# A change to a kernel

A Trainium2 kernel in Tile. Each change is traced through the code before it is run; then its result is given, and at the end why.

## The inputs

From the reference program:

~~~python
kernel_name = 'mk_seq_preln_d2_jaxref_r4_2d83eb'
~~~

The reference program's inputs, by name, type and shape:

~~~text
L0_attn_x: float32 [2, 1024, 512]
L0_attn_Wq: float32 [16, 512, 32]
L0_attn_bq: float32 [16, 32]
L0_attn_Wk: float32 [16, 512, 32]
L0_attn_bk: float32 [16, 32]
L0_attn_Wv: float32 [16, 512, 32]
L0_attn_bv: float32 [16, 32]
L0_attn_Wo: float32 [512, 512]
L0_attn_bo: float32 [512]
L0_ffn_gate_w: float32 [32, 512]
L0_ffn_w_gate_proj: float32 [32, 192, 512]
L0_ffn_w_up_proj: float32 [32, 192, 512]
L0_ffn_w_down_proj: float32 [32, 512, 192]
L1_attn_w_in: float32 [2048, 512]
L1_attn_w_param: float32 [2064, 512]
L1_attn_w_out: float32 [512, 1024]
L1_ffn_lut: float32 [16]
L1_ffn_gate_idx: int32 [1376, 512]
L1_ffn_up_idx: int32 [1376, 512]
L1_ffn_down_idx: int32 [512, 1376]
~~~

## The kernel

This version passes the check below. Parts that the changes do not touch are left out, as marked.

~~~python
from contextlib import ExitStack
from itertools import chain, islice
import concourse.bass as bass
import concourse.tile as tile
from concourse import mybir
from concourse._compat import with_exitstack
F32 = mybir.dt.float32
I32 = mybir.dt.int32
I16 = mybir.dt.int16
U32 = mybir.dt.uint32
BF16 = mybir.dt.bfloat16
AF = mybir.ActivationFunctionType
ALU = mybir.AluOpType
AX = mybir.AxisListType
PSUM = bass.MemoryType.PSUM
DRAM = bass.MemoryType.DRAM
P = 128
B, T, D = 2, 1024, 512
NT = B * T
NBLK = NT // P
NCC = D // P
LN_EPS = 1e-5
F32_MIN = -3.4028234663852886e38
H, DH = 16, 32
NG = H // 4
TBLK = T // P
E, I, TOPK = 32, 192, 8
NPAIR = E // 2
NHC = 2 * I // P
TT = 512
NTT = NT // TT
CAPB = 5
LASTB = 96
# ... lines 34 to 40 stand in the diff
NHP = SH // 2
NCH = 8
ST = 128
NST = T // ST
NSEQ = ST // 64
SCH = ST // CT
FI, NLUT = 1376, 16
NFC = (FI + P - 1) // P
FTAIL = FI - (NFC - 1) * P
def _moments(nc, g, x_sb, blk, mv):
    stats = g["small"].tile([P, 6], F32, tag="ln_st", name="ln_st")
# ... lines 52 to 55 left out
    mv = g["small"].tile([P, n, 2], F32, tag="ln_mv", name="ln_mv")
    for i, blk in enumerate(blocks):
        _moments(nc, g, x_sb, blk, mv[:, i, :])
    rstd = g["small"].tile([P, n], F32, tag="ln_rs", name="ln_rs")
# ... lines 60 to 71 left out
        nc.tensor.transpose(pt[:, cc, :], xn[:, cc * P : (cc + 1) * P], g["ident"])
    nc.scalar.copy(xnT[:, :, blk * P : (blk + 1) * P], pt)
def _layer_norm(nc, g, x_sb, blocks, xnT, pool, psum, tag):
    norms = _norms(nc, g, x_sb, blocks)
    nc.vector.reciprocal(norms[1], norms[1])
    for i, blk in enumerate(blocks):
        xn = _normed(nc, x_sb, i, blk, norms, pool, ("ln_xn", D))
        _turn(nc, g, xn, blk, xnT, psum, tag)
# ... lines 80 to 89 stand in the diff
        self.wr = pool.tile([P, NCC, E], F32, tag="wr", name="wr")
        wr = a["wr"].rearrange("(q f) c e -> c f q e", f=Q)
        for c in range(NCC):
            nc.scalar.dma_start(out=self.wr[c * Q : (c + 1) * Q], in_=wr[c])
        self.ones = pool.tile([P, P], F32, tag="ones", name="ones")
        nc.gpsimd.memset(self.ones, 1.0)
        self.before = pool.tile([P, P], F32, tag="before", name="before")
        nc.gpsimd.affine_select(
# ... lines 98 to 105 stand in the diff
            channel_multiplier=1,
        )
        self.first = pool.tile([P, E], I32, tag="first", name="first")
        nc.gpsimd.iota(self.first, pattern=[[CAP, E]], base=1, channel_multiplier=0)
        self.last = pool.tile([P, E], I32, tag="last", name="last")
        nc.gpsimd.iota(self.last, pattern=[[CAP, E]], base=CAP, channel_multiplier=0)
        self.room = pool.tile([P, E], F32, tag="room", name="room")
# ... lines 113 to 130 left out
    def route(self, blocks, wk, row_of, bank, apart=False):
        tc, g, x_sb = self.tc, self.g, self.x_sb
        nc = tc.nc
        n = len(blocks)
        b0 = blocks[0]
        behind = b0 >= TBLK
        mv = g["small"].tile([P, n, 2], F32, tag="ln_mv", name="ln_mv")
        for i, blk in enumerate(blocks):
# ... lines 139 to 149 stand in the diff
        nc.vector.reciprocal(rstd, rstd)
        xr = []
        logits = wk.tile([P, n, E], F32, tag="logits", name="logits")
        for i, blk in enumerate(blocks):
            row = row_of(blk)
            xr.append(row)
            nc.vector.tensor_scalar(
# ... lines 157 to 163 stand in the diff
            pt = bank("t", [P, NCC, P])
            for cc in range(NCC):
                nc.tensor.transpose(pt[:, cc, :], row[:, cc * P : (cc + 1) * P], g["ident"])
            xT.append(wk.tile([P, NCC, P], F32, tag="rt_xT", name="rt_xT", bufs=n))
# ... lines 168 to 178 left out
        left = wk.tile([P, n, E], F32, tag="left", name="left")
# ... lines 180 to 185 left out
        chosen = wk.tile([P, n, E], F32, tag="chosen", name="chosen")
# ... lines 187 to 211 left out
        slot = wk.tile([P, n, TOPK], F32, tag="slot", name="slot")
        for i in range(n):
            nc.vector.max(slot[:, i, :], key[:, i, :])
        idx = self.pool.tile([P, n, TOPK], U32, tag="idx", name="idx", bufs=3)
# ... lines 216 to 220 left out
        ex = wk.tile([P, n, E], F32, tag="ex", name="ex")
# ... lines 222 to 226 left out
        nc.vector.tensor_tensor(ex, ex, chosen, ALU.mult)
        den = wk.tile([P, n], F32, tag="den", name="den")
        nc.vector.tensor_reduce(den, ex, AX.X, ALU.add)
# ... lines 230 to 242 stand in the diff
        return blocks, xr, idx
    def send(self, routed, places, after=None):
        tc = self.tc
        blocks, xr, idx = routed
        for k in places:
            for i, blk in enumerate(blocks):
                t = tc.nc.gpsimd.indirect_dma_start(
                    out=self.rows[:, :],
                    out_offset=bass.IndirectOffsetOnAxis(ap=idx[:, i, k : k + 1], axis=0),
                    in_=xr[i], in_offset=None,
                )
# ... lines 254 to 261 stand in the diff
                    _after(tc, t, self.mask, mybir.DependencyClass.NoSync)
                self.sent[blk // TBLK][k].append(t)
                yield
    def finish(self, bank):
# ... lines 266 to 268 left out
        most = self.pool.tile([P, 1], F32, tag="most", name="most")
        nc.vector.tensor_reduce(most, more, AX.X, ALU.max)
        nc.vector.tensor_scalar(self.over, most, 0.0, None, ALU.is_gt)
def _after(tc, later, earlier, kind=mybir.DependencyClass.Sync):
    tc.add_manual_dep(
        later.ins, earlier.ins.name, mybir.DependencyInfo(kind, mybir.DependencyReason.DATA)
# ... lines 275 to 281 stand in the diff
        dr = ctx.enter_context(tc.tile_pool(name="at_dr", bufs=2, space=DRAM))
        inner = ctx.enter_context(ExitStack())
        kv = inner.enter_context(tc.tile_pool(name="at_kv", bufs=1))
        wk = inner.enter_context(tc.tile_pool(name="at_wk", bufs=2))
        pp = inner.enter_context(tc.tile_pool(name="at_p", bufs=1))
        rp = inner.enter_context(tc.tile_pool(name="at_row", bufs=4))
        ps_s = inner.enter_context(tc.tile_pool(name="at_ps_s", bufs=4, space=PSUM))
# ... lines 289 to 300 left out
                gates.tile([P, NCC, 2 * I], F32, tag="wgu", name=n, bufs=2),
# ... lines 302 to 313 left out
        bqk = wp.tile([P, 2, NG], F32, tag="bqk", name="bqk")
        nc.scalar.dma_start(out=bqk, in_=a["bqk"])
        bqs = wp.tile([P, NG], F32, tag="bqs", name="bqs")
# ... lines 317 to 340 stand in the diff
        xnT = kv.tile([P, NCC, T], F32, tag="xnT", name="xnT")
        v = kv.tile([P, TBLK, H // 2, 3, DH], F32, tag="v", name="v")
# ... lines 343 to 441 left out
            mx = mxs[i] = g["small"].tile(
                [P, TBLK, 2, 2, 4], F32, tag="mx", name="mx", bufs=2
            )
# ... lines 445 to 491 left out
                nc.tensor.transpose(pt[:, t, :], nm[:, t, :], g["ident"])
# ... lines 493 to 499 left out
        turn = [0]
# ... lines 501 to 503 left out
            sums = dr.tile([4, 512], F32, tag="sums", name="sums")
# ... lines 505 to 511 left out
            sm = g["small"].tile([P, 16], F32, tag="sm", name="sm", bufs=2)
# ... lines 513 to 595 left out
                return rp.tile([P, ROW], F32, tag="row", name="row")
# ... lines 597 to 673 left out
        def group(i, beside, sending):
# ... lines 675 to 688 left out
            for n in range(0, len(blocks), 2):
                if n:
                    next(more, None)
                ps, e = scores(i, *blocks[n])
# ... lines 693 to 699 stand in the diff
                    next(more, None)
# ... lines 701 to 761 left out
def _look_up(tc, g, a, pool, lut, ffn_w):
    nc = tc.nc
    most = FI // 4
    pieces = []
    for src, dst in (("gidx", "wg"), ("uidx", "wu")):
        for cc in range(NCC):
            for part in range(4):
                cols = slice(part * most, (part + 1) * most)
                pieces.append((P, most, a[src][:, cc, cols], ffn_w[dst][:, cc, cols]))
    for part in range(2):
        cols = slice(part * D // 2, (part + 1) * D // 2)
        for fc in range(NFC - 1):
# ... lines 774 to 784 stand in the diff
        nc.scalar.dma_start(out=dst, in_=leaf[0])
    def merge(leaf, bits, j, k):
        nc.vector.copy_predicated(leaf[j], bits[k], leaf[j + (1 << k - 1)])
    more = pool.tile([P, NLUT // 2], F32, tag="more", name="more")
    pairs = lut.rearrange("p (j k) -> p k j", k=2)
    nc.vector.tensor_tensor(more, pairs[:, 1], pairs[:, 0], ALU.subtract)
    idx = load(*pieces[0])
    yield
    short = shorten(idx, *pieces[0])
    done = None
    for i, (n, width, src, dst) in enumerate(pieces):
        follows = pieces[i + 1] if i + 1 < len(pieces) else None
        bits, leaf = [], {}
        for k in range(4):
            bit = pool.tile([P, most], I16, tag=f"bit{k}", name="bit", bufs=1 + (k == 3))
            bits.append(bit[:n, :width])
            nc.vector.tensor_scalar(
                bits[k], short, k, 1, ALU.logical_shift_right, ALU.bitwise_and
            )
        if follows:
            idx = load(*follows)
# ... lines 806 to 812 stand in the diff
                    scale=more[:n, j : j + 1], bias=lut[:n, 2 * j : 2 * j + 1],
                )
        if done:
            merge(*done[1:], 0, 3)
# ... lines 817 to 837 left out
        done = dst, leaf, bits
# ... lines 839 to 841 left out
def _expert_gates(tc, a, loaded):
    nc = tc.nc
    HB = P // 2
    def load(e, pool, bufs):
        wgu = pool.tile([P, NCC, 2 * I], F32, tag="wgu", name="wgu", bufs=bufs)
        m, t = ((0, P), (HB, 0))[e % 2]
        for s, n in enumerate(("wg", "wu")):
            src = a[n][e // 2]
# ... lines 850 to 853 left out
            nc.sync.dma_start(
                out=wgu[:, :, 2 * P + s * HB : 2 * P + (s + 1) * HB],
                in_=src[:, :, c + t : c + t + HB],
# ... lines 857 to 864 stand in the diff
        self.load_gates, self.loaded = load_gates, loaded
        self.banks = {}
        order = [(0, 0), (1, 0), (2, 0), (0, 1), (1, 1)]
        for n in range(3, E):
# ... lines 869 to 876 stand in the diff
    def expert(self, p):
        return E - 1 - self.order[p][0]
    def of_block(self, p, j):
        return LASTB if j == CAPB - FRONTB - 1 else P
    def columns(self, p):
        return self.blocks(p) * P - self.order[p][1] * (P - LASTB)
    def blocks(self, p):
        return (FRONTB, CAPB - FRONTB)[self.order[p][1]]
    def load_rows(self, p):
        if p >= len(self.order):
            return
        tc, e, n = self.tc, self.expert(p), self.blocks(p)
# ... lines 889 to 895 stand in the diff
        r = 1 + e * CAP + back * FRONTB * P
        m = self.columns(p)
        rows = self.router.rows
        pieces = [
            (
                xg[q * Q : (q + 1) * Q, : m // Q],
                rows[r : r + m, q * P : (q + 1) * P].rearrange("(t r) d -> r t d", r=Q),
# ... lines 903 to 915 stand in the diff
                _after(tc, got, s)
            tc.declare_no_dep(
                got.ins, group="sent", keep=[s.ins for s in needed],
                reason="the others bring no row of this part",
            )
            tc.add_to_no_dep_group("read", got.ins)
        self.xg[p] = xg, mark
    def load_weights(self, n):
# ... lines 924 to 928 left out
        HB = P // 2
        nc = self.tc.nc
        wd = self.wds[n] = self.dw.tile([P, 2, D], F32, tag="wd", name="wd", bufs=4)
        src = self.a["wd"][e // 2]
        nc.sync.dma_start(out=wd[:, 0, :], in_=src[:, e % 2 * 2, :])
        tail = src[e % 2 * HB : (e % 2 + 1) * HB, 1, :]
        for r in (0, HB):
            nc.sync.dma_start(out=wd[r : r + HB, 1, :], in_=tail)
# ... lines 937 to 960 stand in the diff
            xg[:, j * NQ : j * NQ + m].rearrange("p t (c f) -> p t c f", f=Q),
        )
    def gates(self, p, m):
# ... lines 964 to 970 stand in the diff
                pg, lhsT=wgu[:, cc, m * P : (m + 1) * P], rhs=xgT[:, cc, :cols],
                start=cc == 0, stop=cc == NCC - 1,
            )
        most = (CAPB - FRONTB) * P
# ... lines 975 to 991 left out
    def down(self, p):
        if p < 0:
            return
        nc = self.tc.nc
# ... lines 996 to 1002 stand in the diff
            pieces.append((j, o, slice(0, D), HB if j else 0))
        sums = [(j, o) for j, o, _, _ in pieces]
# ... lines 1005 to 1009 left out
        for j, o, cols, _ in pieces:
# ... lines 1011 to 1014 left out
        for j, o, cols, r in pieces:
            m = self.of_block(p, j)
            c = (j - 1 if r else j) * P
            nc.tensor.matmul(
# ... lines 1019 to 1042 stand in the diff
        self.turn_block(p + 1, 0)
        yield
        self.gates(p, 1)
        self.turn_block(p + 1, 1)
# ... lines 1047 to 1052 stand in the diff
        for n in range(2):
            self.load_rows(n)
# ... lines 1055 to 1060 left out
            self.turn_block(0, j)
        yield
# ... lines 1063 to 1069 stand in the diff
                self.turn_block(p + 1, j)
            self.down(p - 1)
            yield
# ... lines 1073 to 1080 stand in the diff
            def pool(name, bufs, space=None):
                kw = {} if space is None else {"space": space}
                return ctx.enter_context(
                    tc.tile_pool(name=name, bufs=bufs, reuse_waits="tile", **kw)
                )
            self.banks = {
                "g": (pool("se_ps_g", 4, PSUM), "g", 4),
                "o": (pool("se_ps_o", 2, PSUM), "o", 2),
# ... lines 1089 to 1095 stand in the diff
                        for _ in self.router.send(routed, places, self.first):
                            pass
            for k in range(2):
                send(k)
            for p in (3, 4):
                self.load_rows(p)
            look_up = _look_up(tc, self.g, a, lk, self.g["lut"], self.ffn_w)
            next(look_up)
            for p in range(2, len(self.order)):
                n, back = self.order[p]
                for i, _ in enumerate(self.part(p)):
                    if i == 0 and (p < 4 or not back) and n + (p > 4) < TOPK:
                        send(p if p < 4 else n + 1)
# ... lines 1109 to 1122 stand in the diff
        wk = ctx.enter_context(tc.tile_pool(name="ex_wk", bufs=1))
# ... lines 1124 to 1126 left out
        dr = ctx.enter_context(tc.tile_pool(name="ex_dr", bufs=1, space=DRAM))
        wT = dr.tile([E, NT], F32, tag="wT", name="wT")
        for grp in range(NBLK // 4):
# ... lines 1130 to 1135 left out
            nc.tensor.transpose(pt, lw.rearrange("p b e -> p (b e)"), g["ident"])
            wt = wk.tile([P, P], F32, tag="wt", name="wt")
            nc.vector.tensor_copy(wt, pt)
            for j in range(4):
                t0 = (grp * 4 + j) * P
                nc.sync.dma_start(out=wT[:, t0 : t0 + P], in_=wt[j * E : (j + 1) * E, :])
        for tt in range(NTT):
# ... lines 1143 to 1149 stand in the diff
            norms = _norms(nc, g, x, blocks)
# ... lines 1151 to 1154 left out
            for pair in range(NPAIR):
                w = {}
                for n, m in (("wg", 2 * I), ("wu", 2 * I), ("wd", D)):
                    w[n] = wp.tile([P, NCC if n != "wd" else NHC, m], F32, tag=n, name=n)
                    nc.sync.dma_start(out=w[n], in_=a[n][pair])
                rw = wk.tile([P, NHC, TT], F32, tag="rw", name="rw")
# ... lines 1161 to 1182 left out
                for j, blk in enumerate(blocks):
                    po = ps_o.tile([P, D], F32, tag="o", name="po")
                    for c in range(NHC):
                        nc.tensor.matmul(
                            po, lhsT=hT[:, c, j * P : (j + 1) * P], rhs=w["wd"][:, c, :],
                            start=c == 0, stop=c == NHC - 1,
# ... lines 1189 to 1195 stand in the diff
    with ExitStack() as ctx:
        def pool(name, bufs, space=None):
            kw = {} if space is None else {"space": space}
            return ctx.enter_context(
                tc.tile_pool(name=name, bufs=bufs, reuse_waits="tile", **kw)
            )
        one = pool("ss_one", 1)
        xp = pool("ss_x", 2)
        wk = pool("ss_wk", 2)
        ps_f = pool("ss_ps_f", 2, PSUM)
        ps_t = pool("ss_ps_t", 2, PSUM)
# ... lines 1207 to 1210 left out
        nc.vector.tensor_scalar(mask, tri, 1.0, 1e30, ALU.subtract, ALU.mult)
# ... lines 1212 to 1227 stand in the diff
            rstd = g["small"].tile([P, B], F32, tag="ln_rs", name="ln_rs")
            nc.scalar.activation(rstd, mv[:, :, 1], AF.Sqrt, bias=g["eps"])
# ... lines 1230 to 1240 left out
                    nc.tensor.transpose(pt[:, cc, :], xn[:, cc * P : (cc + 1) * P], g["ident"])
# ... lines 1242 to 1265 left out
            def order(ap):
                return ap.rearrange("n (t h) -> n h t", t=CT)
            nc.vector.tensor_tensor(
                la.rearrange("n (h t) -> n h t", t=CT), order(neg), order(d), ALU.subtract
            )
# ... lines 1271 to 1277 stand in the diff
            nc.tensor.matmul(pc[:, P:], lhsT=tri, rhs=laT, start=True, stop=True)
            c = csT[st] = wk.tile([P, NROW], F32, tag="csT", name="csT", bufs=3)
            nc.vector.tensor_copy(c, pc[:, P:])
            nc.vector.tensor_copy(la, pc[:NROW, :P])
            rows = cs_rows[st] = dr.tile([B, NSEQ, NCH, P], F32, tag="cs_rows", name="cs_rows")
# ... lines 1283 to 1320 left out
        def begin(k):
            st, c = divmod(k, NCH)
            f = ft[st]
            csb = wk.tile([P, NSEQ, B, P], F32, tag="csb", name="csb", bufs=3)
            for s in range(NSEQ):
                nc.sync.dma_start(
                    out=csb[:, s], in_=cs_rows[st][:, s, c, :].partition_broadcast(P)
                )
            pt = ps_t.tile([P, 2, NSEQ, P], F32, tag="t", name="bx_ps")
            for s in range(NSEQ):
                nc.tensor.transpose(pt[:, 0, s, :], f["b"][:, s * NCH + c, :], g["ident"])
                nc.tensor.transpose(pt[:, 1, s, :], f["x"][:, s * NCH + c, :], g["ident"])
            bx = wk.tile([P, 2, NSEQ, B, SD], F32, tag="bx", name="bx")
            nc.scalar.copy(bx.rearrange("p k s b d -> p k s (b d)"), pt)
            dec = wk.tile([P, NSEQ, B, P], F32, tag="dec", name="dec")
            for s, b, r in rows_of(c):
                nc.vector.scalar_tensor_tensor(
                    dec[:, s, b], csb[:, s, b], csT[st][:, r : r + 1], mask,
                    ALU.subtract, ALU.min,
                )
            nc.scalar.activation(dec, dec, AF.Exp)
            xd = cd = ec = None
            if c < NCH - 1:
                xd = wk.tile([P, NSEQ, B, SD], F32, tag="xd", name="xd")
                for s in range(NSEQ):
                    nc.gpsimd.tensor_tensor(
                        xd[:, s], bx[:, 1, s],
                        dec[:, s, :, P - 1 : P].to_broadcast([P, B, SD]), ALU.mult,
                    )
            if c > 0:
                ec = wk.tile([P, NSEQ, P], F32, tag="ec", name="ec")
                for b in range(B):
                    half = slice(b * HB, (b + 1) * HB)
                    nc.scalar.activation(ec[half], csb[half, :, b, :], AF.Exp)
                cd = wk.tile([P, NSEQ, P], F32, tag="cd", name="cd")
                nc.gpsimd.tensor_tensor(cd, f["c"][:, c :: NCH, :], ec, ALU.mult)
            return bx, dec, xd, cd, ec
# ... lines 1358 to 1380 left out
                ps_st = ps_c.tile([P, NSEQ, SD], F32, tag="st", name="ps_st")
# ... lines 1382 to 1428 left out
        def project_out(st):
            for b in range(B):
# ... lines 1431 to 1438 left out
                r = block(st, b) * P
                nc.sync.dma_start(out=x3[r : r + P, :], in_=x)
                yield
# ... lines 1442 to 1447 stand in the diff
            for _ in range(n):
                next(of, None)
        begun = begin(0)
        wgt = weights(0, begun[1])
        for st in range(NST):
            lasts = iter(())
# ... lines 1454 to 1460 stand in the diff
            ahead = prepare(st + 2) if st + 2 < NST else iter(())
            for c in range(NCH):
                k = st * NCH + c
                more = k + 1 < NST * NCH
                if c < NCH - 1:
# ... lines 1466 to 1471 stand in the diff
                    step(ahead)
                step(feats)
# ... lines 1474 to 1481 left out
        for _ in project_out(NST - 1):
            step(lasts)
class _FeedForward:
    def __init__(self, tc, g, x3, out, big):
        self.tc, self.g, self.x3, self.out, self.big = tc, g, x3, out, big
        self.hT, self.xT = {}, {}
# ... lines 1488 to 1492 left out
        for j, blk in enumerate(blocks):
# ... lines 1494 to 1501 left out
    def unit(self, tt, fc, pool, tag):
        nc = self.tc.nc
        wg, wu, _ = self.weights
        n = self.rows(fc)
        p = [q.tile([P, TT], F32, tag=k, name="p" + k) for q, k in self.banks]
        for dst, w in zip(p, (wg, wu)):
# ... lines 1508 to 1513 left out
        nc.scalar.activation(s[:n, :], p[0][:n, :], AF.Silu)
# ... lines 1515 to 1524 stand in the diff
            if i == 0:
                self.room(0)
            nc.vector.reciprocal(norms[1], norms[1])
            for b in range(B):
                xn = _normed(nc, x, b, b, norms, wk, ("xn", D))
                _turn(nc, g, xn, 2 * i + b, self.xT[0], psum, "t")
            yield
        self.done = 0
        for fc in range(NFC):
            self.done = fc + 1
            self.unit(0, fc, wk, "xn")
            yield
    def rest(self):
        tc, g, nc = self.tc, self.g, self.tc.nc
        with ExitStack() as ctx:
            def pool(name, bufs, space=None):
                kw = {} if space is None else {"space": space}
                return ctx.enter_context(
                    tc.tile_pool(name=name, bufs=bufs, reuse_waits="tile", **kw)
                )
            wk = pool("ff_wk", 2)
            self.banks = [(pool("ff_ps_g", 2, PSUM), "g"), (pool("ff_ps_u", 2, PSUM), "u")]
            ps_o = pool("ff_ps_o", 2, PSUM)
            ps_t = pool("ff_ps_t", 2, PSUM)
            wd = self.weights[2]
            def rows_of(tt):
                x = wk.tile([P, TT // P, D], F32, tag="x", name="x")
                self.load(x, self.tokens(tt))
                return x
            def normalise(tt):
                x = rows_of(tt)
                self.room(tt)
                _layer_norm(nc, g, x, range(TT // P), self.xT[tt], wk, ps_t, "t")
                return x
            def down(tt, x):
                for j, blk in enumerate(self.tokens(tt)):
                    po = ps_o.tile([P, D], F32, tag="o", name="po")
                    for fc in range(NFC):
                        n = self.rows(fc)
                        nc.tensor.matmul(
                            po, lhsT=self.hT[tt][fc // 4][:n, fc % 4, j * P : (j + 1) * P],
                            rhs=wd[:n, fc, :], start=fc == 0, stop=fc == NFC - 1,
                        )
                    nc.vector.tensor_tensor(x[:, j, :], x[:, j, :], po, ALU.add)
                    nc.sync.dma_start(
                        out=self.out[blk * P : (blk + 1) * P, :], in_=x[:, j, :]
                    )
            x = rows_of(0)
            pending = None
            for tt in range(NTT):
                for fc in range(0 if tt else self.done, NFC):
                    self.unit(tt, fc, wk, "s")
                if pending is not None:
                    down(*pending)
                pending = (tt, x)
                if tt + 1 < NTT:
                    x = normalise(tt + 1)
            down(*pending)
@with_exitstack
def kernel_body(ctx: ExitStack, tc: tile.TileContext, a: dict, out: bass.AP):
    nc = tc.nc
    const = ctx.enter_context(tc.tile_pool(name="const", bufs=1))
    small = ctx.enter_context(tc.tile_pool(name="small", bufs=4))
    dram = ctx.enter_context(tc.tile_pool(name="dram", bufs=1, space=DRAM))
    ident = const.tile([P, P], F32, tag="ident", name="ident")
# ... lines 1590 to 1603 stand in the diff
        "wu": dram.tile([P, NCC, FI], F32, tag="f_wu", name="f_wu"),
        "wd": dram.tile([P, NFC - 1, D], F32, tag="f_wd", name="f_wd"),
# ... lines 1606 to 1616 stand in the diff
        def make_experts():
            pools = [
# ... lines 1619 to 1625 stand in the diff
    wo = second.enter_context(
        tc.tile_pool(name="ss_wo", bufs=1, side="right", reuse_waits="tile")
    )
    third = ExitStack()
    wf = third.enter_context(
        tc.tile_pool(name="ss_wf", bufs=1, side="right", reuse_waits="tile")
    )
    w = {n: wf.tile([P, NCC, m], F32, tag=n, name=n)
         for n, m in (("wb", SH * SD), ("wc", SH * SD), ("win", 2 * SH * SD))}
# ... lines 1635 to 1640 stand in the diff
                yield nc.sync.dma_start(
                    out=w[n][:, :, c : c + 512], in_=a[n][:, :, c : c + 512]
                )
        yield nc.sync.dma_start(out=w["wout"], in_=a["wout"])
        yield nc.sync.dma_start(out=w["tri"], in_=a["consts"][:, 1, :])
        yield nc.sync.dma_start(out=w["wdt"], in_=a["wdt"])
# ... lines 1647 to 1657 stand in the diff
            tc.tile_pool(name="ff_w", bufs=1, side="right", reuse_waits="tile")
# ... lines 1659 to 1664 left out
        wd = lw.tile([P, NFC, D], F32, tag="wd", name="wd")
        nc.sync.dma_start(out=wd[:, : NFC - 1, :], in_=ffn_w["wd"])
        nc.sync.dma_start(out=wd[:FTAIL, NFC - 1, :], in_=ffn_w["wd_tail"])
# ... lines 1668 to 1674 stand in the diff
    import numpy as np
    head, tok = np.divmod(np.arange(P), CT)
    time = tok * SH + head
# ... lines 1678 to 1741 left out
~~~

## The check

Each version is built for the chip and then run in the instruction-level simulator with its race detector on. The run must end, and the outputs must be finite and agree with the reference within bounds. A version can fail by a data race, a semaphore race, a deadlock, NaN or inf, wrong values, a read of memory that it has not written, or a refusal by the build. The simulator fills memory that was never written with NaN and refuses most reads of bytes that still belong to an earlier tile. Tile gives a tile its slot at its first write; tiles of one tag take their slots in the order in which the code first writes them, while other ready work may be reordered; a deadlock over slots is found when the kernel is built.

## Change 1, to the kernel above

~~~diff
--- before.py
+++ after.py
@@ -34,7 +34,7 @@
 CAP = (CAPB - 1) * P + LASTB
 FRONTB = 2
 BACK = CAP - FRONTB * P
-ROW = D + 1 + E
+ROW = D + E
 Q = 32
 NQ = P // Q
 SH, SD, CT = 16, 64, 8
@@ -80,10 +80,10 @@
 def _by_quarter(row):
     return row[:, :D].rearrange("p (q c f) -> p c q f", q=NQ, f=Q)
 class _Router:
-    def __init__(self, tc, g, x_sb, a, pool, rows, acc, kept, left, ready):
+    def __init__(self, tc, g, x_sb, a, pool, rows, acc, left, slots):
         nc = tc.nc
-        self.tc, self.g, self.x_sb, self.kept = tc, g, x_sb, kept
-        self.pool, self.rows, self.acc, self.left, self.ready = pool, rows, acc, left, ready
+        self.tc, self.g, self.x_sb = tc, g, x_sb
+        self.pool, self.rows, self.acc, self.left, self.slots = pool, rows, acc, left, slots
         self.sent = [[[] for _ in range(TOPK)] for _ in range(B)]
         self.earlier = self.mask = None
         self.over = pool.tile([P, 1], I32, tag="over", name="over")
@@ -98,8 +98,6 @@
             self.before, self.ones, pattern=[[1, P]], compare_op=ALU.is_gt, fill=0.0, base=0,
             channel_multiplier=-1,
         )
-        self.number = pool.tile([P, NBLK], I32, tag="number", name="number")
-        nc.gpsimd.iota(self.number, pattern=[[P, NBLK]], base=0, channel_multiplier=1)
         self.spare = pool.tile([P, NBLK, TOPK], I32, tag="spare", name="spare")
         nc.gpsimd.iota(
             self.spare, pattern=[[P * TOPK, NBLK], [P, TOPK]], base=1 + E * CAP,
@@ -139,11 +137,10 @@
             _moments(nc, g, x_sb, blk, mv[:, i, :])
             if apart and i + 1 < n:
                 yield
-        for to in (self.acc[0], self.kept):
-            nc.sync.dma_start(
-                out=to[b0 * P : (b0 + n) * P, :].rearrange("(n p) d -> p n d", p=P),
-                in_=x_sb[:, b0 : b0 + n, :],
-            )
+        nc.sync.dma_start(
+            out=self.acc[b0 * P : (b0 + n) * P, :].rearrange("(n p) d -> p n d", p=P),
+            in_=x_sb[:, b0 : b0 + n, :],
+        )
         rstd = g["small"].tile([P, n], F32, tag="ln_rs", name="ln_rs")
         nc.scalar.activation(rstd, mv[:, :, 1], AF.Sqrt, bias=g["eps"])
         yield
@@ -157,7 +154,6 @@
                 _by_quarter(row), x_sb[:, blk, :].rearrange("p (c q f) -> p c q f", q=NQ, f=Q),
                 mv[:, i, 0:1], rstd[:, i : i + 1], ALU.subtract, ALU.mult,
             )
-            nc.gpsimd.tensor_copy(row[:, D : D + 1], self.number[:, blk : blk + 1])
         yield
         xT = []
         for row in xr:
@@ -230,13 +226,14 @@
         nc.vector.reciprocal(den, den)
         for i in range(n):
             nc.vector.tensor_scalar(
-                xr[i][:, D + 1 :], ex[:, i, :], den[:, i : i + 1], None, ALU.mult
-            )
-        yield
+                xr[i][:, D:], ex[:, i, :], den[:, i : i + 1], None, ALU.mult
+            )
+        yield
+        nc.vector.tensor_copy(self.slots[:, b0 : b0 + n, :], slot)
         nc.vector.tensor_tensor(chosen, chosen, valid, ALU.subtract)
         miss = wk.tile([P, n, E], F32, tag="miss", name="miss")
         for i in range(n):
-            nc.vector.tensor_tensor(miss[:, i, :], chosen[:, i, :], xr[i][:, D + 1 :], ALU.mult)
+            nc.vector.tensor_tensor(miss[:, i, :], chosen[:, i, :], xr[i][:, D:], ALU.mult)
         nc.sync.dma_start(
             out=self.left[b0 * P : (b0 + n) * P, :].rearrange("(n p) e -> p n e", p=P), in_=miss
         )
@@ -254,8 +251,6 @@
                 tc.declare_no_dep(t.ins, group="sent", reason="distinct slots")
                 tc.declare_no_dep(t.ins, group="read", reason="distinct slots")
                 tc.add_to_no_dep_group("sent", t.ins)
-                for r in self.ready:
-                    _after(tc, t, r)
                 if after is not None:
                     _after(tc, t, after)
                 if self.mask is not None:
@@ -275,7 +270,6 @@
     )
 def _attention(tc, g, x_sb, a, router, gates, load_gates, make_experts):
     nc = tc.nc
-    rows, acc, ready = router.rows, router.acc, router.ready
     with ExitStack() as ctx:
         wp = ctx.enter_context(tc.tile_pool(name="at_w", bufs=1, side="right"))
         ps_f = ctx.enter_context(tc.tile_pool(name="at_ps_f", bufs=2, space=PSUM))
@@ -317,24 +311,6 @@
         bvo = wp.tile([P, 2, D], F32, tag="bvo", name="bvo")
         for i in range(2):
             nc.scalar.dma_start(out=bvo[:, i, :], in_=a["bvo"][i].partition_broadcast(P))
-        blank = rp.tile([P, ROW], F32, tag="row", name="blank")
-        nc.gpsimd.memset(blank, 0.0)
-        nob = wp.tile([P, 1], I32, tag="nob", name="nob")
-        nc.gpsimd.iota(nob, pattern=[[0, 1]], base=NT, channel_multiplier=1)
-        nc.gpsimd.tensor_copy(blank[:, D : D + 1], nob)
-        def clear():
-            for n in range(E * CAPB):
-                yield rows[1 + n * P : 1 + (n + 1) * P, :], blank
-            for n in range(NBLK + 1):
-                yield acc[1][n * P : (n + 1) * P, :], blank[:, :D]
-            yield acc[0][NT : NT + P, :], blank[:, :D]
-        clearing = clear()
-        def clear_some(n, after):
-            for dst, src in islice(clearing, n):
-                t = nc.sync.dma_start(out=dst, in_=src)
-                _after(tc, t, after)
-                if src is blank:
-                    ready.append(t)
         qa = [kv.tile([P, 2, T], F32, tag=f"qa{i}", name=f"qa{i}") for i in range(2)]
         ka = [kv.tile([P, 2, T], F32, tag=f"ka{i}", name=f"ka{i}") for i in range(2)]
         nm = kv.tile([P, 4, P], F32, tag="nm", name="nm")
@@ -693,7 +669,6 @@
                 made.append(ps)
                 next(more, None)
                 made.append(scores(i, *blocks[n + 1])[0])
-                clear_some(8, e)
                 if n not in (0, 2):
                     next(more, None)
                 elif n == 0:
@@ -774,11 +749,11 @@
             pieces.append((P, D // 2, a["didx"][:, fc, cols], ffn_w["wd"][:, fc, cols]))
         pieces.append((FTAIL, D // 2, a["didx_tail"][:, cols], ffn_w["wd_tail"][:, cols]))
     def load(n, width, src, dst):
-        idx = pool.tile([P, most], I32, tag="idx", name="idx", bufs=2)[:n, :width]
+        idx = pool.tile([P, most], I32, tag="idx", name="idx")[:n, :width]
         nc.scalar.dma_start(out=idx, in_=src)
         return idx
     def shorten(idx, n, width, src, dst):
-        short = pool.tile([P, most], I16, tag="short", name="short", bufs=2)[:n, :width]
+        short = pool.tile([P, most], I16, tag="short", name="short")[:n, :width]
         nc.scalar.copy(short, idx)
         return short
     def store(dst, leaf, bits):
@@ -806,7 +781,7 @@
         yield
         def leaves(j):
             for j in (j, j + 1):
-                tag, bufs = ("leaf", 5) if j else ("acc", 2)
+                tag, bufs = ("leaf", 4) if j else ("acc", 2)
                 leaf[j] = pool.tile([P, most], F32, tag=tag, name=tag, bufs=bufs)[:n, :width]
                 nc.scalar.activation(
                     leaf[j], bits[0], AF.Identity,
@@ -857,8 +832,14 @@
             )
         loaded[e] = wgu
     return load
+def _collect(nc, ys, slots, blk, k, to, add):
+    kw = {"compute_op": ALU.add} if add else {}
+    return nc.gpsimd.indirect_dma_start(
+        out=to, out_offset=None, in_=ys[:, :],
+        in_offset=bass.IndirectOffsetOnAxis(ap=slots[:, blk, k : k + 1], axis=0), **kw,
+    )
 class _Experts:
-    def __init__(self, tc, g, a, router, pools, gates, load_gates, loaded):
+    def __init__(self, tc, g, a, router, pools, gates, load_gates, loaded, ys):
         self.tc, self.g, self.a, self.router = tc, g, a, router
         self.wk, self.dw = pools
         self.gates_of = gates, self.dw
@@ -869,8 +850,7 @@
             order += [(n, 0), (n - 1, 1)]
         self.order = order + [(E - 1, 1)]
         self.xg, self.wds, self.turned, self.made = {}, {}, {}, {}
-        self.turn = 0
-        self.both = False
+        self.ys, self.done = ys, {}
     def bank(self, kind, shape, name):
         pool, tag, bufs = self.banks[kind]
         return pool.tile(shape, F32, tag=tag, name=name, bufs=bufs)
@@ -889,7 +869,7 @@
         back = self.order[p][1]
         most = CAPB - FRONTB
         xg = self.wk.tile([P, most * NQ, P], F32, tag="xg", name="xg", bufs=3)
-        mark = self.wk.tile([P, most, 1 + E], F32, tag="mark", name="mark", bufs=3)
+        mark = self.wk.tile([P, most], F32, tag="mark", name="mark", bufs=5)
         needed = [
             s for sent in self.router.sent[: 1 + back] for s in chain(*sent[: E - e])
         ]
@@ -903,13 +883,14 @@
             )
             for q in range(NQ)
         ]
+        c = D + e
         pieces.append((
             mark[:, : n - back],
-            rows[r : r + (n - back) * P, D:].rearrange("(n p) d -> p n d", p=P),
+            rows[r : r + (n - back) * P, c].rearrange("(n p) -> p n", p=P),
         ))
         if back:
             r += (n - 1) * P
-            pieces.append((mark[:LASTB, n - 1], rows[r : r + LASTB, D:]))
+            pieces.append((mark[:LASTB, n - 1 : n], rows[r : r + LASTB, c : c + 1]))
         for to, src in pieces:
             got = tc.nc.sync.dma_start(out=to, in_=src)
             for s in needed:
@@ -937,24 +918,12 @@
     def begin_turn(self, p):
         if p >= len(self.order):
             return
-        n = self.blocks(p)
         most = CAPB - FRONTB
-        xgT = self.wk.tile([P, NCC, most * P], F32, tag="xgT", name="xgT", bufs=2)
-        tok = self.wk.tile([P, most], U32, tag="tok", name="tok", bufs=4)[:, :n]
-        rw = self.wk.tile([P, most], F32, tag="rw", name="rw", bufs=4)[:, :n]
-        self.turned[p] = xgT, tok, rw
-    def marks(self, p):
-        nc, n, mark = self.tc.nc, self.blocks(p), self.xg[p][1]
-        _, tok, rw = self.turned[p]
-        c = 1 + self.expert(p)
-        for m, b in ((P, slice(0, 2)), (LASTB, slice(2, n))):
-            if n >= b.stop > b.start:
-                nc.vector.tensor_copy(rw[:m, b], mark[:m, b, c])
-                nc.vector.tensor_copy(tok[:m, b], mark[:m, b, 0])
+        self.turned[p] = self.wk.tile([P, NCC, most * P], F32, tag="xgT", name="xgT", bufs=2)
     def turn_block(self, p, j):
         if p >= len(self.order) or j >= self.blocks(p):
             return
-        xg, xgT = self.xg[p][0], self.turned[p][0]
+        xg, xgT = self.xg[p][0], self.turned[p]
         m = self.of_block(p, j) // Q
         self.tc.nc.vector.transpose(
             xgT[:, :, j * P : j * P + m * Q].rearrange("p c (t r) -> p t c r", r=Q),
@@ -964,7 +933,7 @@
         nc = self.tc.nc
         HB = P // 2
         cols = self.columns(p)
-        xgT, wgu = self.turned[p][0], self.loaded[self.expert(p)]
+        xgT, wgu = self.turned[p], self.loaded[self.expert(p)]
         pg = self.bank("g", [P, (CAPB - FRONTB) * P], "pg")[:, :cols]
         for cc in range(NCC):
             nc.tensor.matmul(
@@ -996,7 +965,7 @@
         HB, HD = P // 2, D // 2
         n = self.blocks(p)
         hT, hU, _ = self.made[p]
-        wd, (_, tok, rw) = self.wds[self.order[p][0]], self.turned[p]
+        wd, mark = self.wds[self.order[p][0]], self.xg[p][1]
         pieces = []
         for j in (0, n - 1):
             o = self.bank("o", [P, D], "yo")
@@ -1019,24 +988,35 @@
                 o[:m], lhsT=hU[r : r + HB, c : c + m], rhs=wd[r : r + HB, 1, cols],
                 start=False, stop=True,
             )
+        y = self.done[p] = self.wk.tile([P, CAPB - FRONTB, D], F32, tag="y", name="y", bufs=2)
         for j, o in sums:
-            y = self.wk.tile([P, D], F32, tag="y", name="y", bufs=6)
-            to = y.rearrange("p (h d) -> p h d", h=2) if len(o.shape) == 3 else y
             m = self.of_block(p, j)
-            nc.scalar.activation(to[:m], o[:m], AF.Copy, scale=rw[:m, j : j + 1])
-            to = self.turn % 2 if self.both else 1
-            nc.gpsimd.indirect_dma_start(
-                out=self.router.acc[to][:, :],
-                out_offset=bass.IndirectOffsetOnAxis(ap=tok[:m, j : j + 1], axis=0),
-                in_=y[:m], in_offset=None, compute_op=ALU.add,
-            )
-            self.turn += 1
+            to = y[:, j].rearrange("p (h d) -> p h d", h=2) if len(o.shape) == 3 else y[:, j]
+            nc.scalar.activation(to[:m], o[:m], AF.Copy, scale=mark[:m, j : j + 1])
+    def put(self, p):
+        if p < 0:
+            return
+        y, n, back = self.done.pop(p), self.blocks(p), self.order[p][1]
+        r = 1 + self.expert(p) * CAP + back * FRONTB * P
+        pieces = [(
+            self.ys[r : r + (n - back) * P, :].rearrange("(n p) d -> p n d", p=P),
+            y[:, : n - back],
+        )]
+        if back:
+            r += (n - 1) * P
+            pieces.append((self.ys[r : r + LASTB, :], y[:LASTB, n - 1]))
+        for to, src in pieces:
+            t = self.tc.nc.sync.dma_start(out=to, in_=src)
+            self.tc.declare_no_dep(t.ins, group="got", reason="no slots that were read")
+    def collect(self, k, sums):
+        for b in range(B):
+            t = _collect(self.tc.nc, self.ys, self.router.slots, b * TBLK, k, sums[:, b], k > 0)
+            self.tc.add_to_no_dep_group("got", t.ins)
     def part(self, p):
         back = self.order[p - 1] if p else (0, 0)
         if back[1]:
             self.load_weights(back[0] + 3)
         self.gates(p, 0)
-        self.marks(p)
         self.begin_turn(p + 1)
         yield
         self.down(p - 1)
@@ -1047,6 +1027,7 @@
         yield
         self.turn_block(p + 1, 2)
         self.gates(p, 2)
+        self.put(p - 1)
         self.load_rows(p + 3)
         yield
     def ahead(self):
@@ -1063,7 +1044,6 @@
         for p in range(2):
             back = self.order[p]
             self.gates(p, 0)
-            self.marks(p)
             self.begin_turn(p + 1)
             yield
             for j in range(2):
@@ -1073,8 +1053,9 @@
             self.gates(p, 1)
             yield
             self.gates(p, 2)
+            self.put(p - 1)
             yield
-    def rest(self, sends, fetch):
+    def rest(self, sends, fetch, sums):
         tc, a = self.tc, self.a
         nc = tc.nc
         with ExitStack() as ctx:
@@ -1089,7 +1070,6 @@
                 "m": (pool("se_ps_m", 1, PSUM), "m", 1),
             }
             lk = pool("se_lk", 1)
-            self.both = True
             def send(k):
                 for routed, places in sends:
                     if places == [k]:
@@ -1109,14 +1089,20 @@
                     if p > 4:
                         for _ in range((2, 3, 0, 3)[i]):
                             next(look_up, None)
+                done, was_back = self.order[p - 1]
+                k = done - (E - TOPK)
+                if was_back and k >= 0:
+                    self.collect(k, sums)
                 if back and n >= TOPK:
                     got = next(fetch, None)
                     if got:
                         _after(tc, got, self.first)
             self.down(len(self.order) - 1)
+            self.put(len(self.order) - 1)
+            self.collect(TOPK - 1, sums)
             for _ in chain(look_up, fetch):
                 pass
-def _left_over(tc, g, kept, a, left, acc):
+def _left_over(tc, g, a, left, acc):
     nc = tc.nc
     with ExitStack() as ctx:
         wp = ctx.enter_context(tc.tile_pool(name="ex_w", bufs=1))
@@ -1143,7 +1129,7 @@
             blocks = range(TT // P)
             tok = slice(tt * TT, (tt + 1) * TT)
             x = wk.tile([P, TT // P, D], F32, tag="x", name="x")
-            nc.sync.dma_start(out=x, in_=kept[tok, :].rearrange("(n p) d -> p n d", p=P))
+            nc.sync.dma_start(out=x, in_=acc[tok, :].rearrange("(n p) d -> p n d", p=P))
             sums = wk.tile([P, TT // P, D], F32, tag="sums", name="sums")
             nc.sync.dma_start(out=sums, in_=acc[tok, :].rearrange("(n p) d -> p n d", p=P))
             xnT = wk.tile([P, NCC, TT], F32, tag="xnT", name="xnT")
@@ -1189,7 +1175,7 @@
                         )
                     nc.vector.tensor_tensor(sums[:, blk, :], sums[:, blk, :], po, ALU.add)
             nc.sync.dma_start(out=acc[tok, :].rearrange("(n p) d -> p n d", p=P), in_=sums)
-def _state_space(tc, g, a, w, acc, x3, then, big, last):
+def _state_space(tc, g, a, w, acc, products_of, x3, then, big, last):
     nc = tc.nc
     HB = P // 2
     NROW = B * SCH
@@ -1212,16 +1198,24 @@
         def block(st, b):
             return (b * T + st * ST) // P
         xs, xT, cs_rows, csT, gate, ft = {}, {}, {}, {}, {}, {}
-        def prepare(st):
-            x = xs[st] = xp.tile([P, B, D], F32, tag="x", name="x", bufs=3)
-            part = wk.tile([P, B, D], F32, tag="part", name="part", bufs=1)
+        sums, ys, slots = products_of
+        def collect(st):
+            x = xs[st] = xp.tile([P, B, D], F32, tag="x", name="x", bufs=4)
             for b in range(B):
                 r = slice(block(st, b) * P, (block(st, b) + 1) * P)
-                nc.sync.dma_start(out=x[:, b, :], in_=acc[0][r, :])
-                nc.sync.dma_start(out=part[:, b, :], in_=acc[1][r, :])
+                nc.sync.dma_start(out=x[:, b, :], in_=acc[r, :])
+            if st:
+                for k in range(TOPK):
+                    yield
+                    for b in range(B):
+                        _collect(nc, ys, slots, block(st, b), k, x[:, b], True)
+            yield
+        def prepare(st):
+            x = xs[st]
             mv = g["small"].tile([P, B, 2], F32, tag="ln_mv", name="ln_mv")
             for b in range(B):
-                nc.vector.tensor_tensor(x[:, b, :], x[:, b, :], part[:, b, :], ALU.add)
+                if st == 0:
+                    nc.vector.tensor_tensor(x[:, b, :], x[:, b, :], sums[:, b, :], ALU.add)
                 stats = g["small"].tile([P, 6], F32, tag="ln_st", name="ln_st")
                 nc.vector.bn_stats(stats, x[:, b, :])
                 nc.vector.bn_aggr(mv[:, b, :], stats)
@@ -1271,7 +1265,7 @@
             yield
             pt = ps_t.tile([P, NROW], F32, tag="t", name="la_ps")
             nc.tensor.transpose(pt, la, g["ident"][:NROW, :NROW])
-            laT = wk.tile([P, NROW], F32, tag="laT", name="laT", bufs=1)
+            laT = wk.tile([P, NROW], F32, tag="dt", name="laT", bufs=1)
             nc.vector.tensor_copy(laT, pt)
             pc = ps_t.tile([P, P + NROW], F32, tag="t", name="cs_ps")
             nc.tensor.matmul(pc[:NROW, :P], lhsT=laT, rhs=tri, start=True, stop=True)
@@ -1442,6 +1436,10 @@
         def step(it, n=1):
             for _ in range(n):
                 next(it, None)
+        for st in range(3):
+            for _ in collect(st):
+                pass
+        gathering = iter(())
         first, second, feats = prepare(0), prepare(1), features(0)
         for of, n in ((first, 2), (feats, 6), (first, 1), (second, 1), (feats, 6), (first, 1),
                       (second, 1), (feats, 4), (second, 1), (feats, 6), (second, 1), (feats, 11)):
@@ -1454,7 +1452,7 @@
             if st == NST - 1:
                 last.weights = then()
                 last.banks = [(ps_f, "f"), (ps_f, "f")]
-                lasts = last.begin(wk, ps_t)
+                lasts = last.begin(wk, ps_t, sums)
             nc.scalar.activation(gate[st], gate[st], AF.Silu)
             feats = features(st + 1) if st + 1 < NST else iter(())
             out = project_out(st - 1) if st else iter(())
@@ -1466,6 +1464,10 @@
                     nxt = begin(k + 1)
                 if c < 2:
                     step(out)
+                if c == 2:
+                    step(gathering)
+                    gathering = collect(st + 3) if st + 3 < NST else iter(())
+                step(gathering)
                 step(lasts, (1, 0, 2, 2, 1, 1, 1, 1)[c])
                 step(feats, 2)
                 if c >= 4:
@@ -1515,10 +1517,9 @@
         nc.vector.tensor_tensor(
             self.hT[tt][fc // 4][:n, fc % 4, :], s[:n, :], p[1][:n, :], ALU.mult
         )
-    def begin(self, wk, psum):
+    def begin(self, wk, psum, x):
         nc, g = self.tc.nc, self.g
         for i in range(2):
-            x = wk.tile([P, B, D], F32, tag="part", name="part", bufs=1)
             self.load(x, self.tokens(0)[2 * i : 2 * i + 2])
             norms = _norms(nc, g, x, range(B))
             yield
@@ -1590,14 +1591,10 @@
     nc.scalar.dma_start(out=ident, in_=a["consts"][:, 0, :])
     eps = const.tile([P, 1], F32, tag="eps", name="eps")
     nc.vector.memset(eps, LN_EPS)
-    lut = const.tile([P, NLUT], F32, tag="lut", name="lut")
-    nc.scalar.dma_start(out=lut, in_=a["lut"][0].partition_broadcast(P))
-    g = {
-        "small": small, "eps": eps, "ident": ident, "lut": lut,
-    }
+    g = {"small": small, "eps": eps, "ident": ident}
     rows = dram.tile([1 + E * CAP + NT * TOPK, ROW], F32, tag="rows", name="rows")
-    acc = [dram.tile([NT + P, D], F32, tag=f"acc{i}", name=f"acc{i}") for i in range(2)]
-    kept = dram.tile([NT, D], F32, tag="kept", name="kept")
+    ys = dram.tile([1 + E * CAP, D], F32, tag="ys", name="ys")
+    acc = dram.tile([NT, D], F32, tag="acc", name="acc")
     x3 = dram.tile([NT, D], F32, tag="x3", name="x3")
     ffn_w = {
         "wg": dram.tile([P, NCC, FI], F32, tag="f_wg", name="f_wg"),
@@ -1606,11 +1603,17 @@
         "wd_tail": dram.tile([FTAIL, D], F32, tag="f_wdt", name="f_wdt"),
     }
     left = dram.tile([NT, E], F32, tag="left", name="left")
+    slots = const.tile([P, NBLK, TOPK], U32, tag="slots", name="slots")
     first = ExitStack()
     pool = first.enter_context(tc.tile_pool(name="route", bufs=1))
+    lut = g["lut"] = pool.tile([P, NLUT], F32, tag="lut", name="lut")
+    nc.scalar.dma_start(out=lut, in_=a["lut"][0].partition_broadcast(P))
+    zero = pool.tile([P, D // P], F32, tag="zero", name="zero")
+    nc.gpsimd.memset(zero, 0.0)
+    nc.scalar.dma_start(out=ys[0].rearrange("(p d) -> p d", p=P), in_=zero)
     with tc.tile_pool(name="tokens", bufs=1, side="right") as tok:
         x_sb = tok.tile([P, NBLK, D], F32, tag="x", name="x_sb")
-        router = _Router(tc, g, x_sb, a, pool, rows, acc, kept, left, [])
+        router = _Router(tc, g, x_sb, a, pool, rows, acc, left, slots)
         gates = first.enter_context(tc.tile_pool(name="se_w", bufs=1))
         loaded = {}
         load_gates = _expert_gates(tc, a, loaded)
@@ -1619,7 +1622,7 @@
                 first.enter_context(tc.tile_pool(name=n, bufs=1, reuse_waits="tile"))
                 for n in ("se_wk", "se_dw")
             ]
-            return _Experts(tc, g, a, router, pools, gates, load_gates, loaded)
+            return _Experts(tc, g, a, router, pools, gates, load_gates, loaded, ys)
         experts, sends = _attention(tc, g, x_sb, a, router, gates, load_gates, make_experts)
         experts.ffn_w = ffn_w
     second = ExitStack()
@@ -1635,6 +1638,7 @@
     w["wout"] = wo.tile([P, NHP, D], F32, tag="wout", name="wout")
     w["tri"] = wo.tile([P, P], F32, tag="tri", name="tri")
     w["wdt"] = wo.tile([P, NCC, SH], F32, tag="wdt", name="wdt")
+    sums = wo.tile([P, B, D], F32, tag="sums", name="sums")
     def fetch():
         for n in ("wb", "wc", "win"):
             for c in range(0, w[n].shape[2], 512):
@@ -1647,11 +1651,11 @@
     with tc.manual_schedule(
         engines={getattr(mybir.EngineType, n) for n in ("PE", "DVE", "Activation")}
     ):
-        experts.rest(sends, fetch())
+        experts.rest(sends, fetch(), sums)
     some = nc.values_load(router.over[0:1, 0:1], min_val=0, max_val=1)
     first.close()
     with tc.If(some > 0):
-        _left_over(tc, g, kept, a, left, acc[0])
+        _left_over(tc, g, a, left, acc)
     def last_weights():
         third.close()
         lw = second.enter_context(
@@ -1668,7 +1672,7 @@
         return wg, wu, wd
     big = second.enter_context(tc.tile_pool(name="ss_big", bufs=2, reuse_waits="tile"))
     last = _FeedForward(tc, g, x3, out, big)
-    _state_space(tc, g, a, w, acc, x3, last_weights, big, last)
+    _state_space(tc, g, a, w, acc, (sums, ys, slots), x3, last_weights, big, last)
     last.rest()
     second.close()
 def _constants():
~~~

### Trace

1. Hunks in order.
- `ROW` drops from 545 to 544; the token-number column goes, weights sit at `D:`.
- `_Router`: `kept`, `ready`, `number` go; `slots` (SBUF, U32, [128,16,8]) is added and filled from `slot`; `acc` becomes one DRAM tile of `NT` rows.
- `send`: the waits on `ready` go.
- `_attention`: `blank`, `nob`, `clear`, `clear_some` go; `rows` is no longer zero-filled.
- `_look_up`: `idx`, `short` fall to the pool's 1 slot; `leaf` 5 to 4.
- `_collect`: new indirect gather from DRAM `ys` into SBUF, with add when `add`.
- `load_rows`: `mark` becomes [128,3], bufs 5, loaded from column `D + e`.
- `marks`, `tok`, `rw` go; `down` scales by `mark` into `y` [128,3,512], bufs 2; `put` stores `y` to `ys`; `collect` gathers into `sums`.
- `_left_over` reads `acc` for both `x` and `sums`.
- `_state_space`: `collect(st)` loads `x` (bufs 4) and gathers; `part` goes; `laT` moves to tag `dt`.
- `_FeedForward.begin` reuses `sums` as its `x`.
- Body: `ys` [1+E*CAP, D], row 0 zeroed; `lut` moves to pool `route`.

2. Removed clearing, and what went with it. `clear()` wrote `rows[1 + n*P : 1 + (n+1)*P]` for n in `range(E * CAPB)` = 160 blocks, rows 1..20480. CAP = 4*128 + 96 = 608, so expert slots span rows 1..19456: all were covered. The waits removed are the `ready` edges from each scatter to those clears. After the change the only writer of `rows` is the scatter in `send`, `out=self.rows[:, :]` at offsets `idx[:, i, k]`.

3. How many expert rows does the scatter write? 2048 tokens × 8 choices = 16384 rows at most, some of which may go to the spare area from `1 + E*CAP`. Expert slots number 32 × 608 = 19456. At least 3072 slot rows are never written, whatever the inputs.

4. Are those rows read? `load_rows(p)` reads fixed ranges. Front part: r = 1 + e*608, m = 256. Back part: r = 1 + e*608 + 256, m = 3*128 − 32 = 352. Together 608 rows per expert. For p = 0, e = 31: rows 18849..19104; its back part reads 19105..19456. An average expert holds 512 tokens, so about 96 rows of the back part arrive unwritten, NaN in the simulator, in both `xg` and `mark`. These DRAM bytes never belonged to a printed earlier tile; `rows` is in the outer `dram` pool with bufs 1. By the stated rule, unwritten memory is filled with NaN; the check also lists a read of unwritten memory as a failure. The read is certain on every schedule.

5. Where does the NaN go if the read is let through? `vector.transpose` puts the slots on the columns of `xgT`. In `gates`, `rhs=xgT[:, cc, :cols]` contracts over features, so a NaN token stays in its own column of `pg`. In `down`, `lhsT=hU[r:r+HB, c:c+m]` makes tokens the output partitions, so NaN stays in its own row of `o`, `y` and `ys`. Lines 975–991 and 1005–1014 are left out. The activation on NaN columns of `pg` and `scale=mark[:m, j:j+1]` both take NaN operands, so NaN appears on the way in PSUM and SBUF. The gathers address only rows named in `slots`, which belong to real tokens or row 0. The outputs may thus stay finite, but unwritten bytes are read and computed on in every expert that is not full.

6. `slots` values. `ys` has 19457 rows, without a spare area. The copy takes `slot`, not `idx`; `slot` is the top 8 of `key`, and `first` has `base=1`, which fits slot numbers from 1 with 0 for a dropped choice, matching the zeroed `ys[0]` (128 × 4 = 512 floats). Lines 187–211 and 216–220 that form `key` and `idx` are left out; an in-place change of `slot` there cannot be seen. `slots` is written per route before any gather, tracked as an SBUF tile.

7. `collect(k, sums)` order. `max` sorts descending, so place k holds an expert ≤ 31 − k and ≥ 7 − k: the k-th largest has 7 − k distinct experts below it. Expert e has n = 31 − e ≤ 24 + k. `k = done − 24` fires after part p−1 = (24+k, back), whose `put(p - 1)` ran inside `part(p)`; all smaller n were put earlier, since back parts come in rising n. Trips: (24,1) gives k = 0, (30,1) gives k = 6 at the last p, and k = 7 follows `put(len − 1)`. Later puts skip the dependency on group "got"; they write experts < 7 − k, which place k does not address. Gathers keep their read-after-write on earlier puts. k = 0 overwrites `sums[:, b]`, later ones add, ordered as writes to one tile. Closed, given actual rows are disjoint.

8. State-space gathers. Accumulating DMA is issued from GpSimd, which the Trainium skill's "DMA: Bandwidth & Descriptors" names as the only legal issuer, and it warns that accumulates on the same bytes must wait on each other; no no-dep is declared here, so Tile orders them. `collect(st)` has 9 yields for st > 0. `collect(3)` starts at st = 0, c = 2: steps at c = 2..7 give 6, st = 1 c = 0, 1 give 2 more, and the extra step at c = 2 gives the ninth: load, then k = 0..7. `prepare(3)` is `ahead` in st = 1, stepped under `c >= 4`, after completion. Slots of `x`: tiles 0–3 fill 4; tile 4 is first written at st = 1, c = 2, after `project_out(0)` was stepped at c = 0, 1, two yields, releasing tile 0. No cycle.

9. `_look_up` with one slot. `load(*follows)` needs `idx` released by `shorten`, already issued; the next `short` waits for the four `bits` reads on DVE, issued earlier. `leaf` at 4: lines 817–837 are left out. `laT` under tag `dt`, bufs 1: the `dt` tile's last reader precedes `la`, as far as printed; its definition is left out.

10. `mark` at 5 slots: loaded at p+3 in `part(p)`, read until `down(p)` in `part(p+1)`; at the load of p+3, tiles p..p+3 are live, 4. `y` at 2: `put(p−1)` follows `down(p−1)` in the same part. The `mark` source is a strided single column, one descriptor per element, at most 256; legal but slow. `y` is 12 KiB as before; `sums` and the fourth `x` add 4 KiB each, `part` frees 4; the total cannot be formed.

11. `_left_over`: `acc` holds only the residual now, both loads precede the store per tile, so `x` is right. `sums` reuse in `begin` comes long after `prepare(0)`.

12. Weighing. Ordering and slots close. The one certain fact is steps 3–4: `load_rows` reads thousands of `rows` entries that nothing writes. A DMA of NaN-filled DRAM is likely to pass as NaN and meet the compute engines, where NaN turns up on the way; a refusal at the read itself is the second possibility, and a pass through row isolation the third. The forecast is NaN from the unwritten slots.

Verdict before the run: it produces NaN or inf (chance of passing: 30 in 100).

### Result

The version produced NaN or inf.

~~~text
NonfiniteError: rows_67 has 11392 nan elements, 25.28409090909091%
~~~

## Trying a fix

Steps 3 and 4 found it: 11392 of 45056 elements is 89 of a back part's 352 rows in one 128-column piece of `load_rows`. Zeroing the 19456 expert slots before the scatters cures every piece, `mark` included; the removed token numbers and `acc` clears stay out.

~~~diff
--- before.py
+++ after.py
@@ -85,4 +85,5 @@
         self.tc, self.g, self.x_sb = tc, g, x_sb
         self.pool, self.rows, self.acc, self.left, self.slots = pool, rows, acc, left, slots
+        self.ready = []
         self.sent = [[[] for _ in range(TOPK)] for _ in range(B)]
         self.earlier = self.mask = None
@@ -252,4 +253,6 @@
                 tc.declare_no_dep(t.ins, group="read", reason="distinct slots")
                 tc.add_to_no_dep_group("sent", t.ins)
+                for r in self.ready:
+                    _after(tc, t, r)
                 if after is not None:
                     _after(tc, t, after)
@@ -312,4 +315,12 @@
         for i in range(2):
             nc.scalar.dma_start(out=bvo[:, i, :], in_=a["bvo"][i].partition_broadcast(P))
+        blank = rp.tile([P, ROW], F32, tag="row", name="blank")
+        nc.gpsimd.memset(blank, 0.0)
+        clearing = iter(range(E * CAP // P))
+        def clear_some(n, after):
+            for k in islice(clearing, n):
+                t = nc.sync.dma_start(out=router.rows[1 + k * P : 1 + (k + 1) * P, :], in_=blank)
+                _after(tc, t, after)
+                router.ready.append(t)
         qa = [kv.tile([P, 2, T], F32, tag=f"qa{i}", name=f"qa{i}") for i in range(2)]
         ka = [kv.tile([P, 2, T], F32, tag=f"ka{i}", name=f"ka{i}") for i in range(2)]
@@ -670,4 +681,5 @@
                 next(more, None)
                 made.append(scores(i, *blocks[n + 1])[0])
+                clear_some(8, e)
                 if n not in (0, 2):
                     next(more, None)
~~~

The clears are 152 blocks of 128 rows, exactly 19456, issued in 19 calls; the kernel before the change needed 23 calls for its 178 clears. Every scatter waits on them through `ready`, so real rows land last. `blank` takes an existing `row` slot, as before. The remaining risk is a second fault in the new path, chiefly the gathers from `ys` while later puts still run, or a value error there. Chance of passing: 77 in 100.

The patched version passed the check.

The run confirms that zeroed expert slots let every load pass; on a chip it was not run. The patch cures the fault for the check. It gives up part of the removal: `blank`, the clears of `rows` and the scatters' waits return. "Every scatter waits" rests on left-out lines: `send` takes only clears already in `ready`. Those waits were not tested apart from the zero-fill. No fault showed in the `ys` gathers.

## Why change 1 failed

The rule comes from the check: memory never written is NaN, and the report names the DRAM source of the load, so the values need not reach a result. Before the change, `clear` filled every expert slot and the scatters waited on `ready`.

By the printed matmuls, an empty slot stays in its own column and row, and `_collect` addresses only `slots`; parts of `gates` are left out.

On a chip. Only the checker objects to this; by the code and the pages no harm to the result on a chip follows (not run).

The trace in hindsight. The forecast of NaN was right; steps 3 and 4 decided it, and their numbers recount correctly.

Step 12 misplaced the report in "likely to pass as NaN and meet the compute engines": the message names `rows_67`, the source of the load. Row isolation, step 5's doubt, was never reached.

Step 7 reasoned from addressed rows only. At `collect(0, sums)`, `ys` rows 1 to 3648 and 3905 to 4256 are still unwritten inside `in_=ys[:, :]`; the front part (25, 0) of expert 6 was already put to rows 3649 to 3904. The patched version issues the same puts and gathers and passed, which agrees with that reasoning. Step 7's lower bound 7 − k is not general: if a dropped choice has key 0, as step 6 supposes, `max` sorts it last, the kept experts move to earlier places, and place k can name a row whose put comes later. The lines that form `key` are left out, and the messages do not show whether any choice was dropped. Steps 5, 6 and 9 rested partly on left-out lines.

To carry over. When a change removes the zero-fill of a DRAM buffer that a data-dependent scatter fills only partly, count the rows the scatter can write against the fixed ranges later loaded. Unwritten float32 rows in DRAM that a load reads are reported as NaN even if their results would be discarded; rows of an indirect DMA gather's source that no index names are not read.
